# Compressed interaction network, sum pooling and top layers for 512 samples

A Trainium2 kernel in raw Bass, and a series of changes to it. Each change is traced through the code, then its result is given.

The kernel computes three interaction layers for 64 blocks of two embedding dimensions; step i runs layer 1 of block i (`A`), layer 0 of block i+1 (`B`) and layer 2 of block i-1 (`C`) as 18 granules at offsets 0 to 17. For each granule VectorE multiplies two factors into `zf`, ScalarE rounds that into `zh`, GpSimd or VectorE writes the remainder to `zl`, and TensorE accumulates both against split weights in `acc`. ScalarE repeats a hidden half into `he`, and TensorE transposes it into `hr_ps` as a factor for the next layer, while `sel_ps` supplies the selected embeddings. GpSimd, ScalarE, VectorE and TensorE walk the same offsets with unrolled first and last steps and a rolled loop between them, where existence tests use `rep` and semaphore counts use `expr`. Counting semaphores such as `z_done`, `zh_done`, `pe_used`, `he_done` and `hr_done` order every slot reuse, and the pooled sums finally pass through the dense top layers.

## The inputs

The reference program's inputs, by name, type and shape:

~~~text
dense_ctx: float32 [512, 16]
ids: int32 [512, 39]
tbl_0: float32 [12500, 32]
tbl_1: float32 [12500, 32]
tbl_2: float32 [12500, 32]
tbl_3: float32 [1250, 32]
tbl_4: float32 [1000, 32]
tbl_5: float32 [12500, 32]
tbl_6: float32 [12500, 32]
tbl_7: float32 [125000, 32]
tbl_8: float32 [1250, 32]
tbl_9: float32 [1250, 32]
tbl_10: float32 [1250, 32]
tbl_11: float32 [125000, 32]
tbl_12: float32 [12500, 32]
tbl_13: float32 [12500, 32]
tbl_14: float32 [12500, 32]
tbl_15: float32 [125000, 32]
tbl_16: float32 [1250, 32]
tbl_17: float32 [125000, 32]
tbl_18: float32 [1000, 32]
tbl_19: float32 [125000, 32]
tbl_20: float32 [1000, 32]
tbl_21: float32 [1250, 32]
tbl_22: float32 [12500, 32]
tbl_23: float32 [1250, 32]
tbl_24: float32 [1250, 32]
tbl_25: float32 [125000, 32]
tbl_26: float32 [1250, 32]
tbl_27: float32 [12500, 32]
tbl_28: float32 [1000, 32]
tbl_29: float32 [12500, 32]
tbl_30: float32 [1250, 32]
tbl_31: float32 [1000, 32]
tbl_32: float32 [12500, 32]
tbl_33: float32 [12500, 32]
tbl_34: float32 [1250, 32]
tbl_35: float32 [12500, 32]
tbl_36: float32 [1000, 32]
tbl_37: float32 [1250, 32]
tbl_38: float32 [12500, 32]
W_top1: float32 [416, 512]
b_top1: float32 [512]
W_top2: float32 [512, 256]
b_top2: float32 [256]
W_top3: float32 [256, 1]
L0_rec_W0: float32 [1521, 200]
L0_rec_W1: float32 [3900, 200]
L0_rec_W2: float32 [3900, 200]
L0_rec_b0: float32 [200]
L0_rec_b1: float32 [200]
L0_rec_b2: float32 [200]
~~~

## The kernel

This version passes the check below.

~~~python
B, F, D, DENSE = 512, 39, 32, 16
P = 128
UNITS, HALF = 200, 100
CHUNKS = B // P
DB = 2
COLS = DB * P
BLOCKS = CHUNKS * D // DB
MG, NGRP = 5, 25
KT = MG * NGRP
J = (F + MG - 1) // MG
G = HALF // NGRP
KLAST = (F - MG * (J - 1)) * NGRP
SHIFTS = (F + 1) // 2
SPT = 3
K0 = SPT * F
T0 = (SHIFTS + SPT - 1) // SPT
K0LAST = (SHIFTS - SPT * (T0 - 1)) * F
PARTS = 3 * F + 1
TG = 4
QA = J * G // TG
QB = (T0 + TG - 1) // TG
OFFSETS = 2 * QA + QB
TILES = T0 + 2 * J * G
ZF_SLOTS, ZH_SLOTS, ZL_SLOTS = 3, 4, 3
SUB_D = 8
SUB_BLOCKS = SUB_D // DB
SUBS = D // SUB_D
SUM_A_AT, SUM_B_AT, SUM_C_AT = 12, 14, 4
HE_LEAD = 4
ZL_LAG = 2
XT_COPY_AT, A3_COPY_AT, XB_COPY_AT = 17, 20, 12
HR_LEAD = 4
FILLS = ((12, "T", 1), (15, "A3", 1), (16, 0, 1), (0, 1, 0), (4, 2, 0), (5, 3, 0),
         (8, "X0", 0), (9, "X1", 0), (10, "X2", 0), (11, "X3", 0))
POOL_LOW = {0, 2, 4, 6, 7, 9, 11, 13, 15, 17}
def offset_of(kind, q):
    return {"A": 0, "B": QA, "C": QA + QB}[kind] + q
def kind_at(o):
    if o < QA:
        return "A", o
    if o < QA + QB:
        return "B", o - QA
    return "C", o - QA - QB
def exists(kind, i):
    return {"A": 0 <= i <= BLOCKS - 1, "B": -1 <= i <= BLOCKS - 2, "C": 1 <= i <= BLOCKS}[kind]
def build_counts():
    z, low_pool, low_dve, hr, order = {}, {}, {}, {}, []
    for i in range(-1, BLOCKS + 1):
        for o in range(OFFSETS):
            kind, q = kind_at(o)
            if not exists(kind, i):
                continue
            z[kind, i, q] = len(z) + 1
            if o in POOL_LOW:
                low_pool[kind, i, q] = len(low_pool) + 1
            else:
                low_dve[kind, i, q] = len(low_dve) + 1
            if kind != "B" and q % 2 == 0:
                hr[kind, i, q // 2] = len(hr) + 1
                order.append((kind, i, q // 2))
    return z, low_pool, low_dve, hr, order
def build(nc, ids, tables, w0_direct, w0_swapped, w1, w2, sel_in, identity_in, w_top1, w_top1_dense,
          b_top1, w_top2, b_top2, w_top3, dense_t, out):
    import concourse.bass as bass
    from concourse import mybir
    from contextlib import ExitStack
    f32, f32r = mybir.dt.float32, mybir.dt.float32r
    bf16, i32 = mybir.dt.bfloat16, mybir.dt.int32
    ALU, ACT = mybir.AluOpType, mybir.ActivationFunctionType
    Z, LOWP, LOWD, HRN, HR_ORDER = build_counts()
    N_GRANULES = len(Z)
    POOL_SET = set(LOWP)
    class Step:
        def __init__(self, rep, expr=None):
            self.rep, self.expr = rep, expr
        def has(self, kind, di=0):
            return exists(kind, self.rep + di)
        def count(self, f):
            if self.expr is None:
                return f(self.rep)
            slope = (f(self.rep + 6) - f(self.rep)) // 6
            return self.expr * slope + (f(self.rep) - slope * self.rep)
    def run_steps(engine, step, first, unroll, last=BLOCKS + 1):
        for i in range(-2, first):
            step(Step(i))
        end = BLOCKS - 2
        assert (end - first) % unroll == 0
        with engine.Fori(0, (end - first) // unroll) as turn:
            for k in range(unroll):
                step(Step(first + k, turn * unroll + (first + k)))
        for i in range(end, last + 1):
            step(Step(i))
    with ExitStack() as ctx:
        def sb(name, shape, dt=f32):
            return ctx.enter_context(nc.sbuf_tensor(name, shape, dt))
        def sem(name):
            return ctx.enter_context(nc.semaphore(name))
        weights = sb("weights", [P, TILES, 2 * UNITS], f32r)
        xb = sb("x_repeated", [P, 3, J, COLS])
        zf = sb("z_full", [P, ZF_SLOTS, TG, COLS])
        zh = sb("z_high", [P, ZH_SLOTS, TG, COLS], f32r)
        zl = sb("z_low", [P, ZL_SLOTS, TG, COLS], f32r)
        a3 = sb("x_three_times", [P, COLS])
        sel = sb("selection", [P, J + 1 + T0, KT], bf16)
        xt3 = sb("x_parts_transposed", [P, COLS], bf16)
        px = sb("x_parts", [P, 2, DB * PARTS], bf16)
        sum_a = sb("sum_a", [P, 2, DB, UNITS])
        sum_bc = sb("sum_bc", [P, DB, UNITS])
        he = sb("hidden_repeated", [P, 2, DB, KT])
        pooled = sb("pooled", [P, CHUNKS, 2 * UNITS])
        ident = sb("ident", [P, P])
        identb = sb("identb", [P, P], bf16)
        xg = sb("x_gathered", [P, F, D])
        p3 = sb("x_split", [P, SUB_BLOCKS, DB * PARTS], bf16)
        idx = sb("idx", [P, CHUNKS, F], i32)
        parts_dram = nc.dram_tensor("x_parts_dram", [BLOCKS, P, DB * PARTS], bf16, kind="Internal").ap()
        acc = [ctx.enter_context(nc.psum_tensor(f"acc{s}", [P, DB, 512], f32)) for s in range(2)]
        hr_ps = ctx.enter_context(nc.psum_tensor("hr_ps", [P, 2, 512], f32))
        sel_ps = ctx.enter_context(nc.psum_tensor("sel_ps", [P, 2, 512], f32))
        xb_flat = xb[:, :, :, :].rearrange("p a j c -> p (a j c)")
        zf_flat = zf[:, :, :, :].rearrange("p a j c -> p (a j c)")
        GW = J * UNITS
        stage = [xb_flat[:, s * GW:(s + 1) * GW].rearrange("p (t o) -> p t o", o=UNITS) for s in range(3)]
        stage.append(zf_flat[:, 0:GW].rearrange("p (t o) -> p t o", o=UNITS))
        w1t = xb_flat[0:HALF, 0:4 * 512].rearrange("p (k n) -> p k n", k=4)
        w2t = xb_flat[:, 2048:3072].rearrange("p (k n) -> p k n", k=4)
        w3t = xb_flat[:, 3072:3074]
        b1t = xb_flat[:, 3074:3078]
        b2t = xb_flat[:, 3078:3080]
        ht = xb_flat[0:HALF, 3080:5128].rearrange("p (k n) -> p k n", k=4)
        h2 = xb_flat[:, 3080:4104].rearrange("p (k n) -> p k n", k=2)
        h1 = zf_flat[:, 0:2048].rearrange("p (k n) -> p k n", k=4)
        denset = zf_flat[0:DENSE, 2048:2560]
        w1d = zf_flat[0:DENSE, 2560:3072]
        y_row = xb_flat[0:1, 5200:5712]
        const_loaded = sem("const_loaded")
        ids_loaded = sem("ids_loaded")
        stage_loaded = [sem(f"stage_loaded{s}") for s in range(4)]
        w_added = sem("w_added")
        w_high = sem("w_high")
        w_low = sem("w_low")
        identb_ready = sem("identb_ready")
        filled = sem("filled")
        pooled_zero = sem("pooled_zero")
        gathered = sem("gathered")
        split_step = sem("split_step")
        parts_stored = sem("parts_stored")
        px_loaded = [sem(f"px_loaded{s}") for s in range(2)]
        sel_done = sem("sel_done")
        sel_copied = sem("sel_copied")
        bt_half = sem("bt_half")
        he_done = sem("he_done")
        hr_done = sem("hr_done")
        z_done = sem("z_done")
        zh_done = sem("zh_done")
        low_pool = sem("low_pool")
        low_dve = sem("low_dve")
        pe_used = sem("pe_used")
        lo_copied = {k: sem(f"lo_copied_{k}") for k in "ABC"}
        sum_done = {k: sem(f"sum_done_{k}") for k in "ABC"}
        pooled_step = sem("pooled_step")
        pooled_done = {k: sem(f"pooled_done_{k}") for k in "ABC"}
        top_loaded = sem("top_loaded")
        top_t = sem("top_t")
        top_copied = sem("top_copied")
        top_mm = sem("top_mm")
        top_act = sem("top_act")
        out_stored = sem("out_stored")
        ended = {"A": lambda i: i + 1, "B": lambda i: i + 2, "C": lambda i: i}
        def phase_set(kind, i):
            return (3 * i + {"A": 1, "B": 2, "C": 3}[kind]) % 2
        def tiles_of(kind, q):
            if kind == "B":
                return [(t - TG * q, t, K0 + 1 if t == 0 else (K0LAST if t == T0 - 1 else K0),
                         K0LAST if t == T0 - 1 else K0) for t in range(TG * q, min(T0, TG * q + TG))]
            base = T0 + (J * G if kind == "C" else 0)
            rows = []
            for u in range(TG):
                j = TG * (q % 2) + u
                k = KLAST if j == J - 1 else KT
                rows.append((u, base + J * (q // 2) + j, KT + 1 if (q, j) == (0, 0) else k, k))
            return rows
        def before(kind, di, q):
            o = offset_of(kind, q) + OFFSETS * di - ZL_LAG
            k, r = kind_at(o % OFFSETS)
            return k, o // OFFSETS, r
        block = ctx.enter_context(nc.Block())
        @block.sync
        def _(sp):
            sp.dma_start(idx[:, :, :], ids).then_inc(ids_loaded, 16)
            sp.dma_start(stage[0][0:K0 + 1, 0:T0, :], w0_direct).then_inc(stage_loaded[0], 16)
            sp.dma_start(stage[1][0:K0 + 1, 0:T0, :], w0_swapped).then_inc(stage_loaded[1], 16)
            sp.dma_start(sel[0:PARTS, :, :], sel_in).then_inc(const_loaded, 16)
            sp.dma_start(ident[:, :], identity_in).then_inc(const_loaded, 16)
            for n in range(2 * G):
                s = (n + 2) % 4
                if n >= 2:
                    sp.wait_ge(w_high, max(1, n - 2))
                    sp.wait_ge(w_low, max(1, n - 2))
                src = (w1, w2)[n // G]
                g = n % G
                sp.dma_start(stage[s][0:KT + 1, 0:J, :], src[:, J * g:J * (g + 1), :]).then_inc(stage_loaded[s], 16)
            def load_parts(i, k):
                sp.dma_start(px[:, k % 2, :], parts_dram[bass.ds(i, 1), :, :].rearrange("k b n -> b (k n)")
                             ).then_inc(px_loaded[k % 2], 16)
            for k in range(4):
                if k == 0:
                    sp.wait_ge(parts_stored, 16)
                if k >= 2:
                    sp.wait_ge(sel_done, 10 * (k - 2) + 1)
                load_parts(k, k)
            with sp.Fori(1, BLOCKS // 4) as turn:
                sp.wait_ge(parts_stored, turn * 16 + 16)
                for k in range(4):
                    sp.wait_ge(sel_done, turn * 40 + (10 * (k - 2) + 1))
                    load_parts(turn * 4 + k, k)
            sp.wait_ge(z_done, N_GRANULES)
            sp.wait_ge(zh_done, N_GRANULES)
            sp.wait_ge(low_pool, len(LOWP))
            sp.wait_ge(low_dve, len(LOWD))
            for dst, src in ((w1t, w_top1), (w1d, w_top1_dense), (denset, dense_t), (b1t, b_top1), (w2t, w_top2),
                             (b2t, b_top2), (w3t, w_top3)):
                sp.dma_start(dst, src).then_inc(top_loaded, 16)
            sp.wait_ge(top_act, 7)
            sp.dma_start(out.rearrange("b o -> o b"), y_row).then_inc(out_stored, 16)
            sp.wait_ge(out_stored, 16)
        @block.gpsimd
        def _(pool):
            chain = [0]
            def link(ins):
                chain[0] += 1
                ins.then_inc(split_step, 1)
                pool.wait_ge(split_step, chain[0])
            def gather(c, fields):
                for f in fields:
                    pool.indirect_dma_start(xg[:, f, :], None, tables[f],
                                            bass.IndirectOffsetOnAxis(idx[:, c, f:f + 1], 0)).then_inc(gathered, 16)
            def split(c, s):
                n = c * SUBS + s
                if n:
                    pool.wait_ge(parts_stored, 16 * n)
                x = xg[:, :, SUB_D * s:SUB_D * (s + 1)]
                parts = p3[:, :, :].rearrange("p k (e n) -> p (k e) n", e=DB)
                for part in range(3):
                    y = parts[:, :, F * part:F * (part + 1)].rearrange("p d f -> p f d")
                    link(pool.tensor_copy(y, x))
                    if part < 2:
                        link(pool.tensor_tensor(x, x, y, ALU.subtract))
                pool.dma_start(parts_dram[n * SUB_BLOCKS:(n + 1) * SUB_BLOCKS, :, :].rearrange("k b n -> b k n"),
                               p3[:, :, :]).then_inc(parts_stored, 16)
            pool.wait_ge(ids_loaded, 16)
            gather(0, range(F))
            link(pool.memset(p3[:, :, :], 1.0))
            pool.wait_ge(gathered, 16 * F)
            for s in range(SUBS):
                split(0, s)
            def low_part(st, kind, di, q):
                z = lambda i: Z[kind, i + di, q]
                slot_of = Z[kind, st.rep + di, q] - 1
                pool.wait_ge(zh_done, st.count(z))
                if Z[kind, st.rep + di, q] > ZL_SLOTS:
                    pool.wait_ge(pe_used, st.count(lambda i: z(i) - ZL_SLOTS))
                n = len(tiles_of(kind, q))
                pool.tensor_tensor(zl[0:KT, slot_of % ZL_SLOTS, 0:n, :], zf[0:KT, slot_of % ZF_SLOTS, 0:n, :],
                                   zh[0:KT, slot_of % ZH_SLOTS, 0:n, :].bitcast(f32),
                                   ALU.subtract).then_inc(low_pool, 1)
            def step(st):
                for o in range(OFFSETS):
                    kind, q = kind_at(o)
                    lk, ldi, lq = before(kind, 0, q)
                    if st.has(lk, ldi) and (lk, st.rep + ldi, lq) in POOL_SET:
                        low_part(st, lk, ldi, lq)
                if st.expr is None and 0 <= st.rep < 5 * (CHUNKS - 1):
                    c, part = st.rep // 5 + 1, st.rep % 5
                    if part < 3:
                        if part == 0:
                            pool.wait_ge(split_step, chain[0])
                        gather(c, range(13 * part, 13 * part + 13))
                    else:
                        pool.wait_ge(gathered, 16 * F * (c + 1))
                        split(c, 2 * (part - 3))
                        split(c, 2 * (part - 3) + 1)
            run_steps(pool, step, 16, 2)
            pool.wait_ge(parts_stored, 16 * CHUNKS * SUBS)
        @block.scalar
        def _(act):
            act.wait_ge(const_loaded, 32)
            act.activation(identb[:, :], ident[:, :], ACT.Copy).then_inc(identb_ready, 1)
            act.wait_ge(w_added, 1)
            act.activation(weights[0:K0 + 1, 0:T0, 0:UNITS], stage[0][0:K0 + 1, 0:T0, :], ACT.Copy).then_inc(w_high, 1)
            for n in range(2 * G):
                s = (n + 2) % 4
                act.wait_ge(stage_loaded[s], 16 * (1 + (n + 2) // 4))
                act.activation(weights[0:KT + 1, T0 + J * n:T0 + J * (n + 1), 0:UNITS], stage[s][0:KT + 1, :, :],
                               ACT.Copy).then_inc(w_high, 1)
            act.wait_ge(w_low, 1 + 2 * G)
            act.wait_ge(filled, 1)
            def high_part(st, kind, q):
                z = lambda i: Z[kind, i, q]
                n0 = Z[kind, st.rep, q]
                act.wait_ge(z_done, st.count(z))
                if n0 > ZH_SLOTS:
                    act.wait_ge(pe_used, st.count(lambda i: z(i) - ZH_SLOTS))
                n = len(tiles_of(kind, q))
                act.activation(zh[0:KT, (n0 - 1) % ZH_SLOTS, 0:n, :], zf[0:KT, (n0 - 1) % ZF_SLOTS, 0:n, :],
                               ACT.Copy).then_inc(zh_done, 1)
            def copy_small(st, kind, di):
                if not st.has(kind, di):
                    return
                i = st.rep + di
                act.wait_ge(pe_used, st.count(lambda i: Z[kind, i + di, (QB if kind == "B" else QA) - 1]))
                if kind == "A":
                    dst = sum_a[:, i % 2, :, :]
                    if i >= 2:
                        act.wait_ge(pooled_done["A"], st.count(lambda i: ended["A"](i + di - 2)))
                        act.wait_ge(he_done, st.count(lambda i: HRN["C", i + di - 1, G - 1]))
                elif kind == "B":
                    dst = sum_bc[:, :, :]
                    if i >= 2:
                        act.wait_ge(pooled_done["C"], st.count(lambda i: ended["C"](i + di - 1)))
                    elif i >= 0:
                        act.wait_ge(pooled_done["B"], ended["B"](i - 1))
                        act.wait_ge(he_done, HRN["A", i, G - 1])
                else:
                    dst = sum_bc[:, :, :]
                    act.wait_ge(pooled_done["B"], st.count(lambda i: min(ended["B"](i + di), BLOCKS)))
                    if exists("A", i + 1):
                        act.wait_ge(he_done, st.count(lambda i: HRN["A", i + di + 1, G - 1]))
                act.activation(dst, acc[phase_set(kind, i)][:, :, UNITS:2 * UNITS], ACT.Copy).then_inc(lo_copied[kind], 1)
            def repeat_hidden(st, kind, di, g):
                if not st.has(kind, di):
                    return
                i = st.rep + di
                n0 = HRN[kind, i, g]
                if kind == "A":
                    act.wait_ge(sum_done["B"], st.count(lambda i: ended["B"](i + di - 1)))
                    v = sum_bc[:, :, NGRP * g:NGRP * (g + 1)]
                else:
                    act.wait_ge(sum_done["A"], st.count(lambda i: ended["A"](i + di - 1)))
                    v = sum_a[:, (i - 1) % 2, :, NGRP * g:NGRP * (g + 1)]
                if n0 > 2:
                    act.wait_ge(hr_done, st.count(lambda i: HRN[kind, i + di, g] - 2))
                act.activation(he[:, g % 2, :, :].rearrange("p e (r n) -> p e r n", r=MG),
                               v.unsqueeze(2).to_broadcast([P, DB, MG, NGRP]), ACT.Relu).then_inc(he_done, 1)
            def copy_parts(st, di):
                if st.has("B", di):
                    act.wait_ge(sel_done, st.count(lambda i: 10 * (i + di + 1) + 1))
                    act.activation(xt3[0:PARTS, :], sel_ps[0:PARTS, 0, 0:COLS // 2].bitcast(bf16),
                                   ACT.Copy).then_inc(sel_copied, 1)
            def copy_a3(st, di):
                if st.has("B", di):
                    act.wait_ge(sel_done, st.count(lambda i: 10 * (i + di + 1) + 2))
                    if st.rep + di >= 0:
                        act.wait_ge(z_done, st.count(lambda i: Z["B", i + di - 1, QB - 1]))
                    act.activation(a3[0:KT, :], sel_ps[0:KT, 1, 0:COLS], ACT.Copy).then_inc(sel_copied, 1)
            def copy_xb(st, k):
                if st.has("B"):
                    b = st.rep + 1
                    act.wait_ge(sel_done, st.count(lambda i: 10 * (i + 1) + 7 + k))
                    if b >= 3:
                        act.wait_ge(z_done, st.count(lambda i: Z["C", i - 1, QA - 1]))
                    act.activation(xb[0:KT, b % 3, 2 * k:2 * k + 2, :].rearrange("p j c -> p (j c)"),
                                   sel_ps[0:KT, k % 2, :], ACT.Copy).then_inc(sel_copied, 1)
            def step(st):
                for o in range(OFFSETS):
                    if o == SUM_C_AT:
                        copy_small(st, "C", -1)
                    if o == SUM_A_AT:
                        copy_small(st, "A", 0)
                    if o == SUM_B_AT:
                        copy_small(st, "B", 0)
                    if o == XT_COPY_AT % OFFSETS:
                        copy_parts(st, 1 - XT_COPY_AT // OFFSETS)
                    if o == A3_COPY_AT % OFFSETS:
                        copy_a3(st, 1 - A3_COPY_AT // OFFSETS)
                    if XB_COPY_AT <= o < XB_COPY_AT + 4:
                        copy_xb(st, o - XB_COPY_AT)
                    for kind, di in (("A", 0), ("C", 0), ("A", 1)):
                        for g in range(G):
                            if offset_of(kind, 2 * g) + OFFSETS * di - HE_LEAD == o:
                                repeat_hidden(st, kind, di, g)
                    kind, q = kind_at(o)
                    if st.has(kind):
                        high_part(st, kind, q)
            run_steps(act, step, 2, 6)
            for k in range(4):
                act.wait_ge(top_t, k + 1)
                if k == 0:
                    act.wait_ge(z_done, N_GRANULES)
                src = (hr_ps, sel_ps)[k // 2][0:HALF, k % 2, :]
                act.activation(ht[:, k, :], src, ACT.Copy).then_inc(top_copied, 1)
            act.wait_ge(top_loaded, 7 * 16)
            act.wait_ge(low_pool, len(LOWP))
            act.wait_ge(low_dve, len(LOWD))
            for m in range(4):
                act.wait_ge(top_mm, m + 1)
                act.activation(h1[:, m, :], acc[m // 2][:, m % 2, :], ACT.Relu, bias=b1t[:, m:m + 1]).then_inc(top_act, 1)
            for m in range(2):
                act.wait_ge(top_mm, 5 + m)
                act.activation(h2[:, m, :], hr_ps[:, m, :], ACT.Relu, bias=b2t[:, m:m + 1]).then_inc(top_act, 1)
            act.wait_ge(top_mm, 7)
            act.activation(y_row, sel_ps[0:1, 0, :], ACT.Copy).then_inc(top_act, 1)
        @block.vector
        def _(dve):
            dve.memset(zh[:, :, :, :].bitcast(f32), 1.0).then_inc(filled, 1)
            dve.memset(pooled[:, :, :], 0.0).then_inc(pooled_zero, 1)
            dve.wait_ge(stage_loaded[0], 16)
            dve.wait_ge(stage_loaded[1], 16)
            s0, s1 = stage[0][0:K0 + 1, 0:T0, :], stage[1][0:K0 + 1, 0:T0, :]
            dve.tensor_tensor(s0, s0, s1, ALU.add).then_inc(w_added, 1)
            dve.wait_ge(w_high, 1)
            dve.tensor_tensor(weights[0:K0 + 1, 0:T0, UNITS:2 * UNITS], s0,
                              weights[0:K0 + 1, 0:T0, 0:UNITS].bitcast(f32), ALU.subtract).then_inc(w_low, 1)
            for n in range(2 * G):
                w = weights[0:KT + 1, T0 + J * n:T0 + J * (n + 1), :]
                dve.wait_ge(w_high, n + 2)
                dve.tensor_tensor(w[:, :, UNITS:2 * UNITS], stage[(n + 2) % 4][0:KT + 1, :, :],
                                  w[:, :, 0:UNITS].bitcast(f32), ALU.subtract).then_inc(w_low, 1)
            dve.wait_ge(pooled_zero, 1)
            pooled_steps = [0]
            def product(st, kind, q):
                z = lambda i: Z[kind, i, q]
                n0 = Z[kind, st.rep, q]
                slot = (n0 - 1) % ZF_SLOTS
                if n0 > ZF_SLOTS:
                    was = [key for key, value in Z.items() if value == n0 - ZF_SLOTS][0]
                    wk, wi, wq = was
                    di = wi - st.rep
                    if was in POOL_SET:
                        dve.wait_ge(low_pool, st.count(lambda i: LOWP[wk, i + di, wq]))
                    else:
                        dve.wait_ge(low_dve, st.count(lambda i: LOWD[wk, i + di, wq]))
                if kind == "B":
                    for h in range(2):
                        fill = 2 * q + h
                        n = min(2, T0 - 2 * fill)
                        dve.wait_ge(sel_done, st.count(lambda i: 10 * (i + 1) + 3 + fill))
                        if fill == 0:
                            dve.wait_ge(sel_copied, st.count(lambda i: 6 * (i + 1) + 2))
                        ins = dve.tensor_tensor(
                            zf[0:KT, slot, 2 * h:2 * h + n, :],
                            a3[0:KT, :].unsqueeze(1).to_broadcast([KT, n, COLS]),
                            sel_ps[0:KT, fill % 2, 0:n * COLS].rearrange("p (t c) -> p t c", t=n), ALU.mult)
                        ins.then_inc((bt_half, z_done)[h], 1)
                    return
                b = st.rep if kind == "A" else st.rep - 1
                if q == 0 and kind == "A":
                    dve.wait_ge(sel_copied, st.count(lambda i: 6 * i + 6))
                if q % 2 == 0:
                    dve.wait_ge(hr_done, st.count(lambda i: HRN[kind, i, q // 2]))
                j0 = TG * (q % 2)
                dve.tensor_tensor(zf[0:KT, slot, :, :], xb[0:KT, b % 3, j0:j0 + TG, :],
                                  hr_ps[0:KT, (q // 2) % 2, 0:COLS].unsqueeze(1).to_broadcast([KT, TG, COLS]),
                                  ALU.mult).then_inc(z_done, 1)
            def low_part(st, kind, di, q):
                z = lambda i: Z[kind, i + di, q]
                n0 = Z[kind, st.rep + di, q]
                dve.wait_ge(zh_done, st.count(z))
                if n0 > ZL_SLOTS:
                    dve.wait_ge(pe_used, st.count(lambda i: z(i) - ZL_SLOTS))
                n = len(tiles_of(kind, q))
                dve.tensor_tensor(zl[0:KT, (n0 - 1) % ZL_SLOTS, 0:n, :], zf[0:KT, (n0 - 1) % ZF_SLOTS, 0:n, :],
                                  zh[0:KT, (n0 - 1) % ZH_SLOTS, 0:n, :].bitcast(f32),
                                  ALU.subtract).then_inc(low_dve, 1)
            def add_and_pool(st, kind, di):
                if not st.has(kind, di):
                    return
                i = st.rep + di
                dst = sum_a[:, i % 2, :, :] if kind == "A" else sum_bc[:, :, :]
                dve.wait_ge(lo_copied[kind], st.count(lambda i: ended[kind](i + di)))
                dve.tensor_tensor(dst, acc[phase_set(kind, i)][:, :, 0:UNITS], dst, ALU.add).then_inc(sum_done[kind], 1)
                first = 0 if kind == "C" else HALF
                units = UNITS - first
                at = {"B": 0, "A": HALF, "C": 2 * HALF}[kind]
                db = {"A": 0, "B": 1, "C": -1}[kind] + di
                if st.expr is None:
                    c = (st.rep + db) // (BLOCKS // CHUNKS)
                    total = pooled[:, c, at:at + units]
                else:
                    c = (st.expr + db) // (BLOCKS // CHUNKS)
                    total = pooled[:, bass.ds(c, 1), at:at + units].rearrange("p c n -> p (c n)")
                dve.wait_ge(sum_done[kind], st.count(lambda i: ended[kind](i + di)))
                dve.scalar_tensor_tensor(total, dst[:, 0, first:UNITS], 0.0, total, ALU.max, ALU.add
                                         ).then_inc(pooled_step, 1)
                dve.wait_ge(pooled_step, st.count(lambda i: steps_before(i + di, kind) + 1))
                dve.scalar_tensor_tensor(total, dst[:, 1, first:UNITS], 0.0, total, ALU.max, ALU.add
                                         ).then_inc(pooled_done[kind], 1)
            def steps_before(i, kind):
                order = []
                for s in range(-1, BLOCKS + 2):
                    for k, di, o in (("C", -1, SUM_C_AT), ("A", 0, SUM_A_AT), ("B", 0, SUM_B_AT)):
                        if exists(k, s + di):
                            order.append((k, s + di))
                return order.index((kind, i))
            def step(st):
                for o in range(OFFSETS):
                    if o == SUM_C_AT:
                        add_and_pool(st, "C", -1)
                    if o == SUM_A_AT:
                        add_and_pool(st, "A", 0)
                    if o == SUM_B_AT:
                        add_and_pool(st, "B", 0)
                    kind, q = kind_at(o)
                    lk, ldi, lq = before(kind, 0, q)
                    if st.has(lk, ldi) and (lk, st.rep + ldi, lq) not in POOL_SET:
                        low_part(st, lk, ldi, lq)
                    if st.has(kind):
                        product(st, kind, q)
            run_steps(dve, step, 2, 6)
        @block.tensor
        def _(pe):
            pe.wait_ge(identb_ready, 1)
            pe.wait_ge(w_low, 1 + 2 * G)
            def hidden_fill(st, kind, di, g):
                if not st.has(kind, di):
                    return
                n0 = HRN[kind, st.rep + di, g]
                pe.wait_ge(he_done, st.count(lambda i: HRN[kind, i + di, g]))
                if n0 > 2:
                    wk, wi, wg = HR_ORDER[n0 - 3]
                    wdi = wi - st.rep
                    pe.wait_ge(z_done, st.count(lambda i: Z[wk, i + wdi, 2 * wg + 1]))
                for e in range(DB):
                    last = pe.matmul(hr_ps[0:KT, g % 2, e * P:(e + 1) * P], he[:, g % 2, e, :], ident[:, :],
                                     start=True, stop=True, is_transpose=True)
                last.then_inc(hr_done, 1)
            def select(bank, half, which):
                return pe.matmul(sel_ps[0:KT, bank, half * COLS:(half + 1) * COLS], sel[0:PARTS, which, :],
                                 xt3[0:PARTS, :], start=True, stop=True)
            def tensor_fill(st, what, di):
                if not st.has("B", di):
                    return
                b = st.rep + di + 1
                if what == "T":
                    pe.wait_ge(px_loaded[b % 2], st.count(lambda i: 16 * ((i + di + 1) // 2 + 1)))
                    if b >= 1:
                        pe.wait_ge(sel_copied, st.count(lambda i: 6 * (i + di) + 5))
                    for e in range(DB):
                        last = pe.transpose(sel_ps[0:PARTS, 0, e * P // 2:(e + 1) * P // 2].bitcast(bf16),
                                            px[:, b % 2, e * PARTS:(e + 1) * PARTS], identb[:, :])
                    last.then_inc(sel_done, 1)
                    return
                if what == "A3":
                    pe.wait_ge(sel_copied, st.count(lambda i: 6 * (i + di + 1) + 1))
                    select(1, 0, J).then_inc(sel_done, 1)
                    return
                if what in (0, 1, 2, 3):
                    if what == 1:
                        pe.wait_ge(sel_copied, st.count(lambda i: 6 * (i + di + 1) + 2))
                    if what == 2:
                        pe.wait_ge(bt_half, st.count(lambda i: 2 * (i + di + 1) + 1))
                    if what == 3:
                        pe.wait_ge(z_done, st.count(lambda i: Z["B", i + di, 0]))
                    for h in range(min(2, T0 - 2 * what)):
                        last = select(what % 2, h, J + 1 + 2 * what + h)
                    last.then_inc(sel_done, 1)
                    return
                k = int(what[1])
                if k == 0:
                    pe.wait_ge(bt_half, st.count(lambda i: 2 * (i + di + 1) + 2))
                elif k == 1:
                    pe.wait_ge(z_done, st.count(lambda i: Z["B", i + di, 1]))
                else:
                    pe.wait_ge(sel_copied, st.count(lambda i: 6 * (i + di + 1) + 1 + k))
                for h in range(2):
                    last = select(k % 2, h, 2 * k + h)
                last.then_inc(sel_done, 1)
            def granule(st, kind, q):
                i = st.rep
                if q == 0:
                    if kind == "A":
                        pe.wait_ge(sum_done["B"], st.count(lambda i: ended["B"](i - 1)))
                    elif kind == "B" and i >= 2:
                        pe.wait_ge(sum_done["C"], st.count(lambda i: ended["C"](i - 1)))
                    elif kind == "B" and i == 1:
                        pe.wait_ge(sum_done["A"], 1)
                    elif kind == "C" and i < BLOCKS:
                        pe.wait_ge(sum_done["A"], st.count(ended["A"]))
                    elif kind == "C":
                        pe.wait_ge(sum_done["C"], BLOCKS - 2)
                z = lambda i: Z[kind, i, q]
                n0 = Z[kind, i, q] - 1
                key = (kind, i, q)
                pe.wait_ge(zh_done, st.count(z))
                if key in POOL_SET:
                    pe.wait_ge(low_pool, st.count(lambda i: LOWP[kind, i, q]))
                else:
                    pe.wait_ge(low_dve, st.count(lambda i: LOWD[kind, i, q]))
                phase = acc[phase_set(kind, i)]
                last_q = q == (QB if kind == "B" else QA) - 1
                tiles = tiles_of(kind, q)
                for e in range(DB):
                    for u, w, k_high, k_low in tiles:
                        high = zh[0:k_high, n0 % ZH_SLOTS, u, e * P:(e + 1) * P]
                        low = zl[0:k_low, n0 % ZL_SLOTS, u, e * P:(e + 1) * P]
                        pe.matmul(phase[:, e, 0:2 * UNITS], high, weights[0:k_high, w, :],
                                  start=(q == 0 and u == 0), stop=False)
                        last = pe.matmul(phase[:, e, UNITS:2 * UNITS], low, weights[0:k_low, w, 0:UNITS],
                                         start=False, stop=(last_q and u == len(tiles) - 1))
                last.then_inc(pe_used, 1)
            def step(st):
                for o in range(OFFSETS):
                    for kind, di in (("A", 0), ("C", 0), ("A", 1)):
                        for g in range(G):
                            if offset_of(kind, 2 * g) + OFFSETS * di - HR_LEAD == o:
                                hidden_fill(st, kind, di, g)
                    for at, what, di in FILLS:
                        if at == o:
                            tensor_fill(st, what, di)
                    kind, q = kind_at(o)
                    if st.has(kind):
                        granule(st, kind, q)
            run_steps(pe, step, 2, 2)
            for kind in "ABC":
                pe.wait_ge(pooled_done[kind], BLOCKS)
            for k in range(4):
                dst = (hr_ps, sel_ps)[k // 2]
                for c in range(CHUNKS):
                    last = pe.matmul(dst[0:HALF, k % 2, c * P:(c + 1) * P], pooled[:, c, k * HALF:(k + 1) * HALF],
                                     ident[:, :], start=True, stop=True, is_transpose=True)
                last.then_inc(top_t, 1)
            pe.wait_ge(top_loaded, 7 * 16)
            pe.wait_ge(top_copied, 4)
            for m in range(4):
                dst = acc[m // 2][:, m % 2, :]
                for k in range(4):
                    pe.matmul(dst, w1t[:, k, m * P:(m + 1) * P], ht[:, k, :], start=(k == 0), stop=False)
                pe.matmul(dst, w1d[:, m * P:(m + 1) * P], denset, start=False, stop=True).then_inc(top_mm, 1)
            pe.wait_ge(top_act, 4)
            for m in range(2):
                for k in range(4):
                    last = pe.matmul(hr_ps[:, m, :], w2t[:, k, m * P:(m + 1) * P], h1[:, k, :], start=(k == 0),
                                     stop=(k == 3))
                last.then_inc(top_mm, 1)
            pe.wait_ge(top_act, 6)
            for k in range(2):
                last = pe.matmul(sel_ps[0:1, 0, :], w3t[:, k:k + 1], h2[:, k, :], start=(k == 0), stop=(k == 1))
            last.then_inc(top_mm, 1)
def selection():
    import numpy as np
    s = np.zeros((PARTS, J + 1 + T0, KT), np.float32)
    for part in range(3):
        for j in range(J):
            for p in range(KT):
                m = MG * j + p // NGRP
                if m < F:
                    s[F * part + m, j, p] = 1
        for p in range(K0):
            s[F * part + p % F, J, p] = 1
            for t in range(T0):
                shift = SPT * t + p // F
                if shift < SHIFTS:
                    s[F * part + (p % F + shift) % F, J + 1 + t, p] = 1
    s[PARTS - 1, J, K0] = 1
    s[PARTS - 1, J + 1, K0] = 1
    return s
def kernel(**inputs):
    import ml_dtypes
    import numpy as np
    import concourse.bacc as bacc
    from concourse import mybir
    from concourse.bass_utils import run_bass_kernel_spmd
    a = {k: np.ascontiguousarray(v) for k, v in inputs.items()}
    zero = np.zeros((1, UNITS), np.float32)
    rows0 = np.concatenate([a["L0_rec_W0"], a["L0_rec_b0"][None], zero])
    bias_row, zero_row = F * F, F * F + 1
    direct = np.full((K0 + 1, T0), zero_row)
    swapped = np.full((K0 + 1, T0), zero_row)
    for t in range(T0):
        for p in range(K0):
            s, m = SPT * t + p // F, p % F
            if s < SHIFTS:
                n = (m + s) % F
                direct[p, t] = m * F + n
                if s:
                    swapped[p, t] = n * F + m
    direct[K0, 0] = bias_row
    tiles = np.full((KT + 1, G * J), F * HALF + 1)
    for g in range(G):
        for j in range(J):
            for p in range(KT):
                m, n = MG * j + p // NGRP, NGRP * g + p % NGRP
                if m < F:
                    tiles[p, J * g + j] = m * HALF + n
    tiles[KT, 0] = F * HALF
    def packed(layer):
        rows = np.concatenate([a[f"L0_rec_W{layer}"], a[f"L0_rec_b{layer}"][None], zero])
        return rows[tiles]
    arrays = {
        "ids": np.ascontiguousarray(a["ids"].reshape(CHUNKS, P, F).transpose(1, 0, 2)),
        "w0_direct": rows0[direct], "w0_swapped": rows0[swapped],
        "w1": packed(1), "w2": packed(2),
        "sel": selection().astype(ml_dtypes.bfloat16),
        "identity": np.eye(P, dtype=np.float32),
        "w_top1": np.ascontiguousarray(a["W_top1"][:4 * HALF].reshape(4, HALF, 512).transpose(1, 0, 2)),
        "w_top1_dense": a["W_top1"][4 * HALF:],
        "b_top1": np.ascontiguousarray(a["b_top1"].reshape(4, P).T),
        "w_top2": np.ascontiguousarray(a["W_top2"].reshape(4, P, 256).transpose(1, 0, 2)),
        "b_top2": np.ascontiguousarray(a["b_top2"].reshape(2, P).T),
        "w_top3": np.ascontiguousarray(a["W_top3"].reshape(2, P).T),
        "dense_t": np.ascontiguousarray(a["dense_ctx"].T),
    }
    for f in range(F):
        arrays[f"tbl_{f}"] = a[f"tbl_{f}"]
    nc = bacc.Bacc("TRN2", target_bir_lowering=False, num_devices=1)
    dram = {name: nc.dram_tensor(name, v.shape, mybir.dt.from_np(v.dtype), kind="ExternalInput").ap()
            for name, v in arrays.items()}
    out = nc.dram_tensor("y", (B, 1), mybir.dt.float32, kind="ExternalOutput").ap()
    build(nc, dram["ids"], [dram[f"tbl_{f}"] for f in range(F)], dram["w0_direct"], dram["w0_swapped"], dram["w1"],
          dram["w2"], dram["sel"], dram["identity"], dram["w_top1"], dram["w_top1_dense"], dram["b_top1"],
          dram["w_top2"], dram["b_top2"], dram["w_top3"], dram["dense_t"], out)
    result = run_bass_kernel_spmd(nc, [arrays], core_ids=[0])
    return result.results[0]["y"]
~~~

## The check

Each version is built for the chip and then run in the instruction-level simulator with its race detector on. The run must end, and the outputs must be finite and agree with the reference within bounds. A version can fail by a data race (a PSUM bank conflict among them), a semaphore race, a deadlock, NaN or inf, wrong values, a read of memory that it has not written, or a refusal by the build. The simulator fills memory that was never written with NaN and refuses most reads of bytes that still belong to an earlier tile.

## Change 1, to the kernel above

~~~diff
--- before.py
+++ after.py
@@ -26,10 +26,10 @@
 SUB_BLOCKS = SUB_D // DB
 SUBS = D // SUB_D
 SUM_A_AT, SUM_B_AT, SUM_C_AT = 12, 14, 4
-HE_LEAD = 4
+HE_LEAD = 3
 ZL_LAG = 2
 XT_COPY_AT, A3_COPY_AT, XB_COPY_AT = 17, 20, 12
-HR_LEAD = 4
+HR_LEAD = 5
 FILLS = ((12, "T", 1), (15, "A3", 1), (16, 0, 1), (0, 1, 0), (4, 2, 0), (5, 3, 0),
          (8, "X0", 0), (9, "X1", 0), (10, "X2", 0), (11, "X3", 0))
 POOL_LOW = {0, 2, 4, 6, 7, 9, 11, 13, 15, 17}
@@ -557,11 +557,11 @@
                     return
                 k = int(what[1])
                 if k == 0:
-                    pe.wait_ge(bt_half, st.count(lambda i: 2 * (i + di + 1) + 2))
+                    pe.wait_ge(bt_half, st.count(lambda i: 2 * (i + 1) + 2))
                 elif k == 1:
-                    pe.wait_ge(z_done, st.count(lambda i: Z["B", i + di, 1]))
+                    pe.wait_ge(z_done, st.count(lambda i: Z["B", i, 1]))
                 else:
-                    pe.wait_ge(sel_copied, st.count(lambda i: 6 * (i + di + 1) + 1 + k))
+                    pe.wait_ge(sel_copied, st.count(lambda i: 6 * (i + 1) + 1 + k))
                 for h in range(2):
                     last = select(k % 2, h, 2 * k + h)
                 last.then_inc(sel_done, 1)
~~~

The change lowers `HE_LEAD` to 3, raises `HR_LEAD` to 5, and drops `di` from the three waits that guard the `X0` to `X3` fills. Two things are to be checked: whether ScalarE can reach each `repeat_hidden` without needing a `pe_used` or `sel_done` count that TensorE issues only after the matching `hidden_fill`, and whether every `X` entry of `FILLS` has `di` equal to 0.

ScalarE now runs `repeat_hidden` for C at offsets 7, 9, 11, 13, for the next A at 15 and 17, and for A's groups 2 and 3 at 1 and 3. TensorE's `hidden_fill` for each stands two offsets earlier. For a fill at o, ScalarE must finish `high_part` through o+1; with four `zh` slots that needs `pe_used` through o-3, and TensorE has issued through o-1. The `copy_small` calls at 4, 12 and 14 need granules 17 of the previous step, 7 and 9, issued before the fills at 5, 11 and 13. The fill's own `z_done` wait reaches no further than product o+2, whose `zf` slot needs the low part of o-1, hence `pe_used` through o-4.

For `sel_done`, the repeat at 13 follows `copy_xb` 1 (X1 at 9, fill at 11). The repeat at 15 follows `copy_xb` 3 (X3 at 11, fill at 13). The one at 17 follows `copy_parts` (T at 12, fill at 15), and the one at 3 follows `copy_a3` (A3 at 15 of the previous step). Every count is issued earlier.

`FILLS` holds `(8, "X0", 0), (9, "X1", 0), (10, "X2", 0), (11, "X3", 0)`. With `di` 0, `i + di + 1` equals `i + 1`, and `Z["B", i + di, 1]` equals `Z["B", i, 1]`, so all three waits keep their values.

Verdict: it passes the check.

Result: the version passed the check.

## Change 2, to the kernel above

~~~diff
--- before.py
+++ after.py
@@ -21,15 +21,16 @@
 QB = (T0 + TG - 1) // TG
 OFFSETS = 2 * QA + QB
 TILES = T0 + 2 * J * G
-ZF_SLOTS, ZH_SLOTS, ZL_SLOTS = 3, 4, 3
+ZF_SLOTS, ZH_SLOTS, ZL_SLOTS = 4, 3, 3
 SUB_D = 8
 SUB_BLOCKS = SUB_D // DB
 SUBS = D // SUB_D
-SUM_A_AT, SUM_B_AT, SUM_C_AT = 12, 14, 4
-HE_LEAD = 4
+SUM_AT = {"A": 12, "B": 14, "C": 4}
+COPY_SMALL_AT = {"A": 12, "B": 14, "C": 4}
+HE_AT = {("A", 0): 15, ("A", 1): 18, ("C", 0): 6, ("C", 1): 10}
 ZL_LAG = 2
 XT_COPY_AT, A3_COPY_AT, XB_COPY_AT = 17, 20, 12
-HR_LEAD = 4
+HR_AT = {("A", 0): 14, ("A", 1): 17, ("C", 0): 5, ("C", 1): 9}
 FILLS = ((12, "T", 1), (15, "A3", 1), (16, 0, 1), (0, 1, 0), (4, 2, 0), (5, 3, 0),
          (8, "X0", 0), (9, "X1", 0), (10, "X2", 0), (11, "X3", 0))
 POOL_LOW = {0, 2, 4, 6, 7, 9, 11, 13, 15, 17}
@@ -363,11 +364,11 @@
                                    sel_ps[0:KT, k % 2, :], ACT.Copy).then_inc(sel_copied, 1)
             def step(st):
                 for o in range(OFFSETS):
-                    if o == SUM_C_AT:
+                    if o == COPY_SMALL_AT["C"]:
                         copy_small(st, "C", -1)
-                    if o == SUM_A_AT:
+                    if o == COPY_SMALL_AT["A"]:
                         copy_small(st, "A", 0)
-                    if o == SUM_B_AT:
+                    if o == COPY_SMALL_AT["B"]:
                         copy_small(st, "B", 0)
                     if o == XT_COPY_AT % OFFSETS:
                         copy_parts(st, 1 - XT_COPY_AT // OFFSETS)
@@ -375,10 +376,11 @@
                         copy_a3(st, 1 - A3_COPY_AT // OFFSETS)
                     if XB_COPY_AT <= o < XB_COPY_AT + 4:
                         copy_xb(st, o - XB_COPY_AT)
-                    for kind, di in (("A", 0), ("C", 0), ("A", 1)):
-                        for g in range(G):
-                            if offset_of(kind, 2 * g) + OFFSETS * di - HE_LEAD == o:
-                                repeat_hidden(st, kind, di, g)
+                    for g in range(G):
+                        for kind in "CA":
+                            at = HE_AT[kind, g // 2]
+                            if o == at % OFFSETS:
+                                repeat_hidden(st, kind, (kind == "A") - at // OFFSETS, g)
                     kind, q = kind_at(o)
                     if st.has(kind):
                         high_part(st, kind, q)
@@ -446,11 +448,11 @@
                 b = st.rep if kind == "A" else st.rep - 1
                 if q == 0 and kind == "A":
                     dve.wait_ge(sel_copied, st.count(lambda i: 6 * i + 6))
-                if q % 2 == 0:
-                    dve.wait_ge(hr_done, st.count(lambda i: HRN[kind, i, q // 2]))
+                if q % 4 == 0:
+                    dve.wait_ge(hr_done, st.count(lambda i: HRN[kind, i, q // 2 + 1]))
                 j0 = TG * (q % 2)
                 dve.tensor_tensor(zf[0:KT, slot, :, :], xb[0:KT, b % 3, j0:j0 + TG, :],
-                                  hr_ps[0:KT, (q // 2) % 2, 0:COLS].unsqueeze(1).to_broadcast([KT, TG, COLS]),
+                                  hr_ps[0:KT, q // 4, (q // 2 % 2) * COLS:(q // 2 % 2 + 1) * COLS].unsqueeze(1).to_broadcast([KT, TG, COLS]),
                                   ALU.mult).then_inc(z_done, 1)
             def low_part(st, kind, di, q):
                 z = lambda i: Z[kind, i + di, q]
@@ -488,17 +490,17 @@
             def steps_before(i, kind):
                 order = []
                 for s in range(-1, BLOCKS + 2):
-                    for k, di, o in (("C", -1, SUM_C_AT), ("A", 0, SUM_A_AT), ("B", 0, SUM_B_AT)):
+                    for k, di, o in (("C", -1, SUM_AT["C"]), ("A", 0, SUM_AT["A"]), ("B", 0, SUM_AT["B"])):
                         if exists(k, s + di):
                             order.append((k, s + di))
                 return order.index((kind, i))
             def step(st):
                 for o in range(OFFSETS):
-                    if o == SUM_C_AT:
+                    if o == SUM_AT["C"]:
                         add_and_pool(st, "C", -1)
-                    if o == SUM_A_AT:
+                    if o == SUM_AT["A"]:
                         add_and_pool(st, "A", 0)
-                    if o == SUM_B_AT:
+                    if o == SUM_AT["B"]:
                         add_and_pool(st, "B", 0)
                     kind, q = kind_at(o)
                     lk, ldi, lq = before(kind, 0, q)
@@ -516,12 +518,12 @@
                     return
                 n0 = HRN[kind, st.rep + di, g]
                 pe.wait_ge(he_done, st.count(lambda i: HRN[kind, i + di, g]))
-                if n0 > 2:
-                    wk, wi, wg = HR_ORDER[n0 - 3]
+                if n0 > 4:
+                    wk, wi, wg = HR_ORDER[n0 - 1 - g % 2 - 3]
                     wdi = wi - st.rep
                     pe.wait_ge(z_done, st.count(lambda i: Z[wk, i + wdi, 2 * wg + 1]))
                 for e in range(DB):
-                    last = pe.matmul(hr_ps[0:KT, g % 2, e * P:(e + 1) * P], he[:, g % 2, e, :], ident[:, :],
+                    last = pe.matmul(hr_ps[0:KT, g // 2, (g % 2) * COLS + e * P:(g % 2) * COLS + (e + 1) * P], he[:, g % 2, e, :], ident[:, :],
                                      start=True, stop=True, is_transpose=True)
                 last.then_inc(hr_done, 1)
             def select(bank, half, which):
@@ -600,10 +602,11 @@
                 last.then_inc(pe_used, 1)
             def step(st):
                 for o in range(OFFSETS):
-                    for kind, di in (("A", 0), ("C", 0), ("A", 1)):
-                        for g in range(G):
-                            if offset_of(kind, 2 * g) + OFFSETS * di - HR_LEAD == o:
-                                hidden_fill(st, kind, di, g)
+                    for g in range(G):
+                        for kind in "CA":
+                            at = HR_AT[kind, g // 2]
+                            if o == at % OFFSETS:
+                                hidden_fill(st, kind, (kind == "A") - at // OFFSETS, g)
                     for at, what, di in FILLS:
                         if at == o:
                             tensor_fill(st, what, di)
~~~

The change trades a `zh` slot for a `zf` slot, packs two hidden groups into each `hr_ps` bank, and schedules them by `HE_AT` and `HR_AT`. Two things are to be checked: whether the `z_done` wait in `hidden_fill` covers the last `product` reading the bank's earlier pair, and whether ScalarE reaches each `repeat_hidden` with three `zh` slots without needing `pe_used` counts TensorE issues after that `hidden_fill`.

`product` reads bank `q // 4`, so q 3 is the last reader of bank 0 and q 7 of bank 1. C(1) has groups 9 to 12. For 9 and 10, `HR_ORDER[n0 - 1 - g % 2 - 3]` is entry 5, A(1) group 1, and `2 * wg + 1` gives q 3. For 11 and 12 it is entry 7, A(1) group 3, giving q 7. Only the first four groups skip the wait, and they fill both banks for the first time. In the other direction, `q % 4 == 0` waits for `q // 2 + 1`, the pair's second group.

Fills stand at offsets 5, 9, 14 and 17, their `repeat_hidden` at 6, 10, 15 and 0 of the next step. For a fill at o, ScalarE must finish `high_part` through o; three `zh` slots need `pe_used` through o-3, and TensorE has issued through o-1. `copy_small` before them needs granule 17 of the earlier step, 7 or 9.

The furthest `z_done` wait is the fill at 17 for product 17. Four `zf` slots make that depend on the low part of 13, and VectorE passes the low part of 14 first, needing `pe_used` through 11. TensorE has issued 16.

Verdict: it passes the check.

Result: the version passed the check.

## Change 3, to the kernel above

~~~diff
--- before.py
+++ after.py
@@ -26,10 +26,10 @@
 SUB_BLOCKS = SUB_D // DB
 SUBS = D // SUB_D
 SUM_A_AT, SUM_B_AT, SUM_C_AT = 12, 14, 4
-HE_LEAD = 4
+HE_LEAD = 3
 ZL_LAG = 2
 XT_COPY_AT, A3_COPY_AT, XB_COPY_AT = 17, 20, 12
-HR_LEAD = 4
+HR_LEAD = 5
 FILLS = ((12, "T", 1), (15, "A3", 1), (16, 0, 1), (0, 1, 0), (4, 2, 0), (5, 3, 0),
          (8, "X0", 0), (9, "X1", 0), (10, "X2", 0), (11, "X3", 0))
 POOL_LOW = {0, 2, 4, 6, 7, 9, 11, 13, 15, 17}
~~~

The change lowers `HE_LEAD` to 3 and raises `HR_LEAD` to 5, so ScalarE writes `he` one offset later and TensorE transposes it one offset earlier. Two things are to be checked: whether ScalarE reaches each `repeat_hidden` without needing a `pe_used` count TensorE raises only after the waiting `hidden_fill`, and whether `repeat_hidden` of A's last group precedes the `copy_small` of C that waits for its `he_done`.

`offset_of(kind, 2 * g) + OFFSETS * di - HE_LEAD` puts ScalarE's repeats at 7, 9, 11, 13 for C, 15 and 17 for the next A, then 1 and 3. `HR_LEAD` puts the fills at 5, 7, 9, 11, 13, 15, 17 and 1, two offsets earlier. A fill at o therefore holds TensorE after granule o-1 while ScalarE runs `high_part` through o+1. `pe_used` must reach `z(i) - ZH_SLOTS`, which is granule o-3. The `copy_small` calls in between need granule 17 of the previous step (at 4), 7 (at 12) and 9 (at 14), all issued before the fills at 5, 11 and 13. VectorE's product o+1, where A or C, reads the group transposed at o-4, and product o+2, the furthest that a fill itself waits for, needs the low part of o-1 for its `zf` slot, hence `pe_used` through o-4, so `z_done` also advances.

A's last group has `offset_of` 6, so its `repeat_hidden` runs at offset 3. `copy_small(st, "C", -1)` runs at `SUM_C_AT`, 4, and overwrites `sum_bc` after waiting for `HRN["A", i + di + 1, G - 1]`, that same group. ScalarE issues the repeat one offset ahead of its own wait. The repeat needs `hr_done` of A's group 1, transposed at 15 of the previous step, so the wait is always met.

Verdict: it passes the check.

Result: the version passed the check.

## Change 4, on top of change 3

~~~diff
--- before.py
+++ after.py
@@ -83,12 +83,11 @@
     def run_steps(engine, step, first, unroll, last=BLOCKS + 1):
         for i in range(-2, first):
             step(Step(i))
-        end = BLOCKS - 2
-        assert (end - first) % unroll == 0
-        with engine.Fori(0, (end - first) // unroll) as turn:
+        assert (BLOCKS - 1 - first) % unroll == 0
+        with engine.Fori(0, (BLOCKS - 1 - first) // unroll) as turn:
             for k in range(unroll):
                 step(Step(first + k, turn * unroll + (first + k)))
-        for i in range(end, last + 1):
+        for i in range(BLOCKS - 1, last + 1):
             step(Step(i))
     with ExitStack() as ctx:
         def sb(name, shape, dt=f32):
@@ -280,7 +279,7 @@
                         pool.wait_ge(gathered, 16 * F * (c + 1))
                         split(c, 2 * (part - 3))
                         split(c, 2 * (part - 3) + 1)
-            run_steps(pool, step, 16, 2)
+            run_steps(pool, step, 15, 2)
             pool.wait_ge(parts_stored, 16 * CHUNKS * SUBS)
         @block.scalar
         def _(act):
@@ -382,7 +381,7 @@
                     kind, q = kind_at(o)
                     if st.has(kind):
                         high_part(st, kind, q)
-            run_steps(act, step, 2, 6)
+            run_steps(act, step, 3, 6)
             for k in range(4):
                 act.wait_ge(top_t, k + 1)
                 if k == 0:
@@ -506,7 +505,7 @@
                         low_part(st, lk, ldi, lq)
                     if st.has(kind):
                         product(st, kind, q)
-            run_steps(dve, step, 2, 6)
+            run_steps(dve, step, 3, 6)
         @block.tensor
         def _(pe):
             pe.wait_ge(identb_ready, 1)
@@ -610,7 +609,7 @@
                     kind, q = kind_at(o)
                     if st.has(kind):
                         granule(st, kind, q)
-            run_steps(pe, step, 2, 2)
+            run_steps(pe, step, 3, 2)
             for kind in "ABC":
                 pe.wait_ge(pooled_done[kind], BLOCKS)
             for k in range(4):
~~~

The change ends the rolled loop of `run_steps` one step later, at `BLOCKS - 1`, and starts it one step earlier on GpSimd and one step later on ScalarE, VectorE and TensorE. Two things are to be checked: whether every gather and `split` step of GpSimd still lies before its loop, and whether each `has("B", 1)` decided from `rep` in `tensor_fill` and `copy_parts` also holds for the loop's last step.

After chunk 0, which it handles before its steps, GpSimd gathers and splits only when `st.expr is None and 0 <= st.rep < 5 * (CHUNKS - 1)`, which is steps 0 to 14. With `first` 15 its unrolled steps are -2 to 14, so all fifteen still lie before the loop.

TensorE's loop covers steps 3 to 62 in 30 turns, with `rep` only 3 or 4. `has("B", 1)` therefore tests 4 or 5 and is true on every turn, although B ends at 62 and step 62 asks for B(63). At offset 12 of step 62 the `"T"` fill takes block 64 and waits for `px_loaded[0]` to reach 16*(32+1) = 528. SP loads 4 + 15*4 = 64 blocks, 32 per slot, so the semaphore ends at 512.

TensorE has finished C's granule 1 of step 62, number 1122. ScalarE's granule 1127 needs `pe_used` 1123, as does GpSimd's low part of 1126. VectorE then lacks `zh_done` 1127 and stops after product 1128, while SP, past its loads, waits for `z_done` 1152. `copy_parts` has the same fault at offset 17, asking `sel_done` 641 of 640, but ScalarE stops at offset 16. Nothing can move.

Verdict: it deadlocks.

Result: the version deadlocked.

~~~text
DeadlockException: Deadlock detected!
simulate(): machine quiescent with 7 timeline(s) still parked — deadlock:
  The program has branches, so an instruction said to be still to come may never run.
  Core 0: PE is stuck at I-6551 (RegisterAlu, just before kernel.py:538): px_loaded0 (Sem115) is 512 and must be >= 528. Everything found on this core that adds to it has run; SP I-125 (DMACopy, kernel.py:203) is the last in program order.
  Core 0: SP is stuck at I-140 (EventSemaphore, just before kernel.py:222): z_done (Sem122) is 1128 and must be >= 1152. DVE I-4545 (TensorTensor, kernel.py:451) would add 1, but comes 3 instructions after I-4540, where DVE is stuck; 23 more instructions would add to it.
[cut]
~~~
